# A change to a kernel

A Trainium2 kernel in Tile. Each change is traced through the code before it is run; then its result is given, and at the end why.

## The inputs

From the reference program:

~~~python
kernel_name = 'mk_adj_resnorm_d2_adj_512_2eb7de'
def setup_inputs(seed: int = 0):
    np.random.seed(seed)
    _w = jnp.asarray
    def _rec_inputs():
        import jax
        import jax.numpy as jnp
        _gk = jax.random.key(seed)
        x = -0.000929 + 1 * jax.random.normal(jax.random.fold_in(_gk, 1), (32, 512, 512), jnp.float32)
        _a = jax.random.bernoulli(jax.random.fold_in(_gk, 2), 0.03125, (512, 512))
        adj = _a.astype(jnp.int32)
        return x, adj
    x, adj = _rec_inputs()
    def _L0_gnn_setup():
        import jax, jax.numpy as jnp
        import numpy as np
        B, K, DIN, DOUT = (32, 64, 512, 512)
        key = jax.random.key(seed)
        k1, k2, k3, k4 = jax.random.split(key, 4)
        x = jax.random.normal(k1, (B, K, DIN), dtype=jnp.float32)
        adj = jax.random.randint(k2, (K, K), 0, 2, dtype=jnp.int32)
        W = jax.random.normal(k3, (DOUT, 2 * DIN), dtype=jnp.float32) * 0.02
        b = jax.random.normal(k4, (DOUT,), dtype=jnp.float32) * 0.02
        return {'x': x, 'adj': adj, 'W': W, 'b': b}
    _L0_gnn_all = _L0_gnn_setup()
    _L0_gnn_in = {k: v for k, v in _L0_gnn_all.items() if k in ('W', 'b', )}
    del _L0_gnn_all
    def _L1_gnn_setup():
        import jax, jax.numpy as jnp
        import numpy as np
        D_MODEL = 512
        NUM_HEADS = 8
        D_HEAD = D_MODEL // NUM_HEADS
        B, N = (4, 2048)
        key = jax.random.key(seed)
        ks = jax.random.split(key, 10)
        s = 1.0 / np.sqrt(D_MODEL)
        inp = {'h': jax.random.normal(ks[0], (B, N, D_MODEL), dtype=jnp.float32), 'adj': jax.random.randint(ks[1], (N, N), 0, 2, dtype=jnp.int32), 'Wq': jax.random.uniform(ks[2], (D_MODEL, D_MODEL), jnp.float32, -s, s), 'bq': jax.random.uniform(ks[3], (D_MODEL,), jnp.float32, -s, s), 'Wk': jax.random.uniform(ks[4], (D_MODEL, D_MODEL), jnp.float32, -s, s), 'bk': jax.random.uniform(ks[5], (D_MODEL,), jnp.float32, -s, s), 'Wv': jax.random.uniform(ks[6], (D_MODEL, D_MODEL), jnp.float32, -s, s), 'bv': jax.random.uniform(ks[7], (D_MODEL,), jnp.float32, -s, s), 'Wo': jax.random.uniform(ks[8], (D_MODEL, D_MODEL), jnp.float32, -s, s), 'bo': jax.random.uniform(ks[9], (D_MODEL,), jnp.float32, -s, s)}
        return inp
    _L1_gnn_all = _L1_gnn_setup()
    _L1_gnn_in = {k: v for k, v in _L1_gnn_all.items() if k in ('Wq', 'bq', 'Wk', 'bk', 'Wv', 'bv', 'Wo', 'bo', )}
    del _L1_gnn_all
    return {
        "x": x,
        "adj": adj,
        "L0_gnn_W": _L0_gnn_in["W"],
        "L0_gnn_b": _L0_gnn_in["b"],
        "L1_gnn_Wq": _L1_gnn_in["Wq"],
        "L1_gnn_bq": _L1_gnn_in["bq"],
        "L1_gnn_Wk": _L1_gnn_in["Wk"],
        "L1_gnn_bk": _L1_gnn_in["bk"],
        "L1_gnn_Wv": _L1_gnn_in["Wv"],
        "L1_gnn_bv": _L1_gnn_in["bv"],
        "L1_gnn_Wo": _L1_gnn_in["Wo"],
        "L1_gnn_bo": _L1_gnn_in["bo"],
    }
~~~

## The kernel

This version passes the check below.

~~~python
from contextlib import ExitStack
from types import SimpleNamespace
import concourse.bass as bass
import concourse.tile as tile
from concourse import mybir
from concourse.masks import make_identity
from concourse._compat import with_exitstack
FT = mybir.dt.float32
FR = mybir.dt.float32r
BF = mybir.dt.bfloat16
I32 = mybir.dt.int32
AF = mybir.ActivationFunctionType
OP = mybir.AluOpType
AX = mybir.AxisListType
P = 128
H = 8
EPS = 1e-5
BIG = 1e30
SAFE = 1e18
@with_exitstack
def gnn_attention_kernel(
    ctx: ExitStack,
    tc: tile.TileContext,
    x: bass.AP,
    adj: bass.AP,
    wiT: bass.AP,
    wjT: bass.AP,
    b0: bass.AP,
    wqT: bass.AP,
    bq: bass.AP,
    wkT: bass.AP,
    bk: bass.AP,
    wvT: bass.AP,
    bv: bass.AP,
    woT: bass.AP,
    bo: bass.AP,
    out: bass.AP,
):
    nc = tc.nc
    B, N, D = x.shape
    NC = N // P
    DC = D // P
    HP = H // 2
    HD = D // H
    Q = N // 2
    QSCALE = HD ** -0.5
    assert N == 512 and D == 512 and HD == 64
    const = ctx.enter_context(tc.tile_pool(name="const", bufs=1))
    psum = ctx.enter_context(tc.tile_pool(name="psum", bufs=2, space=bass.MemoryType.PSUM))
    dram = ctx.enter_context(tc.tile_pool(name="dram", bufs=1, space=bass.MemoryType.DRAM))
    ctx.enter_context(tc.manual_schedule())
    fast = ctx.enter_context(ExitStack())
    pools = SimpleNamespace(work=fast.enter_context(tc.tile_pool(name="work", bufs=2)))
    def work(shape, name, bufs, dtype=FT):
        return pools.work.tile(shape, dtype, name=name, bufs=bufs)
    def big():
        return work([P, 4, N], "big", 6)
    def mm_tile(bank):
        return psum.tile([P, 512], FT, name="mm" + bank, bufs=1)
    def ov_tile():
        return psum.tile([P, 512], FT, name="ov", bufs=2)
    def sc_tile():
        return psum.tile([P, 2, N], FT, name="sc", bufs=2)
    def turn_tile():
        return sc_tile()[:, 0, :]
    XT, XD, AX_T, HT, MV = {}, {}, {}, {}, {}
    QT, KT, V, OT = {}, {}, {}, {}
    TX, TA, TH, TO = {}, {}, {}, {}
    def rows(ap):
        return ap.rearrange("(c p) d -> p c d", p=P)
    def load_x(b):
        XT[b] = work([P, NC, D], "xh", 3)
        nc.sync.dma_start(XT[b], rows(x[b]))
    def load_row(name, src):
        t = const.tile([P, D], FT, name=name)
        nc.gpsimd.dma_start(t, bass.AP(tensor=src.tensor, offset=src.offset, ap=[[0, P], [1, D]]))
        return t
    def load_col(name, src):
        t = const.tile([P, DC], FT, name=name)
        nc.gpsimd.dma_start(t, src)
        return t
    def load_w(t, src, eng):
        eng.dma_start(t, rows(src))
        return t
    adj_i = work([P, NC, N], "big", 6, I32)
    nc.sync.dma_start(adj_i, rows(adj))
    wo = work([P, NC, D], "xh", 3)
    load_x(0)
    W = {}
    W["wj"] = load_w(big(), wjT, nc.scalar)
    W["wi"] = load_w(big(), wiT, nc.scalar)
    W["wv"] = load_w(work([P, NC, D], "v", 2), wvT, nc.sync)
    W["wq"] = load_w(work([P, NC, D], "v", 2), wqT, nc.scalar)
    ident = const.tile([P, P], FT, name="ident")
    make_identity(nc, ident)
    ones = const.tile([P, P], FT, name="ones")
    nc.gpsimd.memset(ones, 1.0)
    mhalf = const.tile([P, 1], FT, name="mhalf")
    nc.gpsimd.memset(mhalf, -0.5)
    b0_r = load_row("b0_r", b0)
    bo_r = load_row("bo_r", bo)
    bq_c = load_col("bq_c", bq)
    bk_c = load_col("bk_c", bk)
    bv_c = const.tile([P, DC], FT, name="bv_c")
    nc.gpsimd.dma_start(bv_c, bv.rearrange("(c p) -> p c", p=P))
    nc.gpsimd.tensor_scalar(bq_c, bq_c, QSCALE, 1.0, op0=OP.mult, op1=OP.mult)
    adj_f = big()
    nc.vector.tensor_copy(adj_f, adj_i)
    def turned(adj_f, t):
        for jc in range(NC):
            pt = turn_tile()
            for ic in range(NC):
                nc.tensor.transpose(pt[:, ic * P:(ic + 1) * P], adj_f[:, ic, jc * P:(jc + 1) * P], ident)
            nc.scalar.copy(t[:, jc, :], pt)
        return t
    adjT = turned(adj_f, big())
    W["wk"] = load_w(big(), wkT, nc.sync)
    W["wo"] = load_w(wo, woT, nc.sync)
    load_x(1)
    deg_c = const.tile([P, NC], FT, name="deg_c")
    nc.vector.reduce_sum(deg_c, adj_f, axis=AX.X)
    deg_r = const.tile([P, N], FT, name="deg_r")
    pd = mm_tile("a")
    for jc in range(NC):
        nc.tensor.matmul(pd, ones, adjT[:, jc, :], start=(jc == 0), stop=(jc == NC - 1))
    nc.scalar.copy(deg_r, pd)
    told = const.tile([P, B * HP + 1], FT, name="told")
    adjR = const.tile([P, NC, N], FR, name="adjR")
    nc.scalar.copy(adjR, adjT)
    SPLIT = {}
    def split(b, dc):
        xs = XT[b][:, :, dc * P:(dc + 1) * P]
        hi = work([P, NC, P], "xhi", 2, FR)
        lo = work([P, NC, P], "xlo", 2, FR)
        nc.scalar.copy(hi, xs)
        nc.gpsimd.tensor_sub(lo, xs, hi.bitcast(FT))
        SPLIT[b, dc] = (hi, lo)
    def ahead(b):
        split(b, 0)
        split(b, 1)
    ahead(0)
    RING = 12
    WS = {}
    def ring_tile():
        return work([P, 2, Q], "ring", RING)
    def combine(name, eng):
        w = W[name]
        if name == "wq":
            nc.scalar.mul(w, w, QSCALE)
        a11, a12, a21, a22 = [w[:, 2 * j:2 * j + 2, Q * i:Q * i + Q] for i in range(2) for j in range(2)]
        s1, s2, s3, s4, n22 = [ring_tile() for _ in range(5)]
        eng.tensor_tensor(s1, a21, a22, op=OP.add)
        eng.tensor_tensor(s2, s1, a11, op=OP.subtract)
        eng.tensor_tensor(s4, a12, s2, op=OP.subtract)
        eng.tensor_tensor(s3, a11, a21, op=OP.subtract)
        nc.scalar.mul(n22, a22, -1.0)
        for i, t in ((1, a11), (2, a12), (6, s2), (7, s3), (4, n22), (5, s1), (3, s4)):
            WS[name, i] = dram.tile([P, 2, Q], FT, name=f"{name}_{i}")
            nc.sync.dma_start(WS[name, i], t)
    KEYS, TILES = [], []
    ring = SimpleNamespace(used=0)
    def prefetch():
        while len(TILES) < min(len(KEYS), ring.used + RING):
            t = ring_tile()
            nc.sync.dma_start(t, WS[KEYS[len(TILES)]])
            TILES.append(t)
    def take(key):
        t = TILES[ring.used]
        assert KEYS[ring.used] == key
        ring.used += 1
        return t
    def ln_stats(mv, y):
        st = work([P, 6], "st", 4)
        nc.vector.bn_stats(st, y)
        nc.vector.bn_aggr(mv[:, 0:2], st)
        nc.gpsimd.tensor_scalar(mv[:, 2:3], mv[:, 1:2], EPS, 1.0, op0=OP.add, op1=OP.mult)
        nc.gpsimd.tensor_tensor(mv[:, 3:4], mv[:, 2:3], mhalf, OP.pow)
        nc.gpsimd.tensor_scalar(mv[:, 4:5], mv[:, 0:1], mv[:, 3:4], -1.0, op0=OP.mult, op1=OP.mult)
    def ln_apply(mv, y):
        nc.scalar.activation(y, y, AF.Identity, bias=mv[:, 4:5], scale=mv[:, 3:4])
    def stats(b, half):
        for ic in range(2 * half, 2 * half + 2):
            MV[b, ic] = work([P, 5], "mv", 12)
            ln_stats(MV[b, ic], XT[b][:, ic, :])
    def apply(b, half):
        for ic in range(2 * half, 2 * half + 2):
            ln_apply(MV.pop((b, ic)), XT[b][:, ic, :])
    def l0_gather(b, dc, adjT=None):
        xt = XT[b]
        if dc == 0:
            XD[b] = big()
            AX_T[b] = big()
        pt = turn_tile()
        for jc in range(NC):
            nc.tensor.transpose(pt[:, jc * P:(jc + 1) * P], xt[:, jc, dc * P:(dc + 1) * P], ident)
        nc.vector.tensor_mul(XD[b][:, dc, :], pt, deg_r)
        pm = mm_tile("b")
        if adjT is None:
            parts = SPLIT.pop((b, dc))
            for w in range(2):
                for jc in range(NC):
                    nc.tensor.matmul(pm, parts[w][:, jc, :], adjR[:, jc, :],
                                     start=(w == 0 and jc == 0), stop=(w == 1 and jc == NC - 1))
        else:
            for jc in range(NC):
                nc.tensor.matmul(pm, xt[:, jc, dc * P:(dc + 1) * P], adjT[:, jc, :],
                                 start=(jc == 0), stop=(jc == NC - 1))
        nc.scalar.copy(AX_T[b][:, dc, :], pm)
        if adjT is None and dc + 2 < DC:
            split(b, dc + 2)
    def base(b, half):
        for ic in range(2 * half, 2 * half + 2):
            y = XT[b][:, ic, :]
            nc.vector.scalar_tensor_tensor(y, b0_r, deg_c[:, ic:ic + 1], y, op0=OP.mult, op1=OP.add)
    def l0_norm(b, ic):
        y = XT[b][:, ic, :]
        if ic == 0:
            HT[b] = big()
        pt = turn_tile()
        for dc in range(DC):
            nc.tensor.transpose(pt[:, dc * P:(dc + 1) * P], y[:, dc * P:(dc + 1) * P], ident)
        nc.scalar.copy(HT[b][:, :, ic * P:(ic + 1) * P], pt.rearrange("p (c i) -> p c i", c=DC))
    def add_bo(b, half):
        for ic in range(2 * half, 2 * half + 2):
            y = XT[b][:, ic, :]
            nc.gpsimd.tensor_add(y, y, bo_r)
    def quarter(src, j, n):
        return src[:, 2 * j:2 * j + 2, Q * n:Q * n + Q]
    def ot_quarter(b):
        return lambda j, n: OT[b, j][:, :, Q * n:Q * n + Q]
    def combos(T, b, quarters, which, part=None):
        if b not in T:
            T[b] = big().rearrange("p t (c i) -> p t c i", c=2)
        c = slice(0, Q) if part is None else slice(part * P, part * P + P)
        t1, t2, t3, t4 = [T[b][:, i, :, c] for i in range(4)]
        b11, b12, b21, b22 = [quarters(j, n)[:, :, c] for j in range(2) for n in range(2)]
        for i in which:
            dst, p, q = {1: (t1, b12, b11), 2: (t2, b22, t1), 3: (t3, b22, b12), 4: (t4, t2, b21)}[i]
            nc.gpsimd.tensor_tensor(dst, p, q, op=OP.subtract)
    GROUP = {1: "X", 2: "X", 6: "Y", 7: "Y", 4: "Y", 5: "Z", 3: "Z"}
    OPEN = {}
    NAMES = {"l0": ("wi", "wj"), "pj": ("wo",), "v": ("wv",), "q": ("wq",), "k": ("wk",)}
    def sources(kind, b):
        if kind == "l0":
            return [(lambda j, n: quarter(XD[b], j, n), TX[b] if b in TX else None),
                    (lambda j, n: quarter(AX_T[b], j, n), TA[b] if b in TA else None)]
        if kind == "pj":
            return [(ot_quarter(b), TO[b] if b in TO else None)]
        return [(lambda j, n: quarter(HT[b], j, n), TH[b] if b in TH else None)]
    def piece(kind, b, i, bank):
        g = GROUP[i]
        first = (kind, b, g) not in OPEN
        if first:
            OPEN[kind, b, g] = mm_tile(bank)
        pm = OPEN[kind, b, g]
        terms = []
        for name, (quarters, T) in zip(NAMES[kind], sources(kind, b)):
            a = {1: (0, 0), 2: (1, 0), 3: (1, 1)}.get(i)
            terms.append((take((name, i)), quarters(*a) if a else T[:, {5: 0, 6: 1, 7: 2, 4: 3}[i]]))
        for c in range(2):
            for n, (w, t) in enumerate(terms):
                for kc in range(2):
                    cut = slice(c * P, (c + 1) * P)
                    lhs, rhs = (w[:, kc, cut], t[:, kc, :]) if kind in "qk" else (t[:, kc, cut], w[:, kc, :])
                    nc.tensor.matmul(pm[:, c * Q:(c + 1) * Q], lhs, rhs, start=first,
                                     stop=(kc == 1 and n == len(terms) - 1), skip_group_check=True)
                    first = False
        prefetch()
        pm = pm.rearrange("p (c i) -> p c i", c=2)
        if i == 1:
            p1 = OPEN[kind, b, "p1"] = work([P, 2, Q], "p1", 3)
            nc.scalar.copy(p1, pm)
        p1 = OPEN[kind, b, "p1"]
        f, n = {1: (0, 0), 2: (0, 0), 6: (0, 1), 3: (0, 1), 4: (1, 0), 7: (1, 1), 5: (1, 1)}[i]
        if kind in ("l0", "pj"):
            y = XT[b]
            if i == 1:
                for n, f in ((1, 0), (1, 1), (0, 1)):
                    d = quarter(y, n, f)
                    nc.gpsimd.tensor_tensor(d, d, p1, op=OP.add)
            else:
                d = quarter(y, n, f)
                nc.vector.tensor_tensor(d, d, pm, op=OP.add)
        elif kind == "v":
            if i == 1:
                V[b] = work([P, NC, D], "v", 2)
            d = quarter(V[b], n, f)
            if i == 2:
                nc.scalar.copy(d, pm)
            elif i in (6, 7, 4):
                nc.vector.tensor_tensor(d, pm, p1, op=OP.add)
            elif i != 1:
                nc.vector.tensor_tensor(d, d, pm, op=OP.add)
        else:
            T, bias = (QT, bq_c) if kind == "q" else (KT, bk_c)
            if i != 1 and (b, f) not in T:
                T[b, f] = work([P, 2, N], kind, 3)
            if i in (6, 7):
                nc.vector.tensor_tensor(T[b, f][:, :, Q * n:Q * n + Q], pm, p1, op=OP.add)
            elif i != 1:
                for c in range(2):
                    d = T[b, f][:, c, Q * n:Q * n + Q]
                    bc = bias[:, 2 * f + c:2 * f + c + 1]
                    if i == 2:
                        nc.scalar.activation(d, pm[:, c, :], AF.Identity, bias=bc, scale=1.0)
                    else:
                        o = p1[:, c, :] if i == 4 else d
                        nc.vector.scalar_tensor_tensor(d, pm[:, c, :], bc, o, op0=OP.add, op1=OP.add)
    E, ES, PV, RL = {}, {}, {}, {}
    def scores(b, hp, kc):
        ps = sc_tile()
        for s in range(2):
            r = slice(s * HD, (s + 1) * HD)
            nc.tensor.matmul(ps[:, s, :], KT[b, hp // 2][r, hp % 2, kc * P:(kc + 1) * P],
                             QT[b, hp // 2][r, hp % 2, :], start=True, stop=True)
        e = E[kc] = work([P, 2, N], "e", 4)
        nc.scalar.activation(ps, ps, AF.Exp)
        nc.vector.tensor_tensor(e, ps, edge[:, kc:kc + 1, :].to_broadcast([P, 2, N]), op=OP.mult)
    def presum(hp, half):
        if half == 0:
            ES[hp] = work([P, 2, N], "es", 1)
            nc.gpsimd.tensor_add(ES[hp], E[0], E[1])
        else:
            for kc in (2, 3):
                nc.vector.tensor_add(ES[hp], ES[hp], E[kc])
    def values(b, hp, half):
        if half == 0:
            PV[hp] = ov_tile()
        for kc in range(2 * half, 2 * half + 2):
            for s in range(2):
                c0 = hp * P + s * HD
                nc.tensor.matmul(PV[hp][s * HD:(s + 1) * HD, :], V[b][:, kc, c0:c0 + HD], E[kc][:, s, :],
                                 start=(kc == 0), stop=(kc == NC - 1))
    def sums(b, hp):
        pl = ov_tile()
        for s in range(2):
            nc.tensor.matmul(pl[s * HD:(s + 1) * HD, :], ones[:, :HD], ES[hp][:, s, :], start=True, stop=True)
        RL[hp] = (pl, work([P, N], "rl", 1))
    def invert(b, hp, part):
        pl, rl = RL[hp]
        c = slice(part * P, (part + 1) * P)
        nc.vector.reciprocal(rl[:, c], pl[:, c])
    def tell(b, hp):
        pl, rl = RL[hp]
        j = b * HP + hp
        nc.vector.tensor_tensor_reduce(pl, pl, rl, 1.0, 0.0, OP.add, OP.add, told[:, j:j + 1])
    def scale(b, hp):
        if hp % 2 == 0:
            OT[b, hp // 2] = work([P, 2, N], "oT", 3)
        nc.vector.tensor_mul(OT[b, hp // 2][:, hp % 2, :], PV[hp], RL[hp][1])
    def rest(b, hp):
        return [(invert, b, hp, c) for c in range(4)] + [(tell, b, hp), (scale, b, hp)]
    def store(b):
        nc.sync.dma_start(rows(out[b]), XT.pop(b))
    PC, TR, GA = 1.73, 0.44, 1.9
    FLUSH = (0.0, None)
    def z(f, *a):
        return (0.0, f, *a)
    def pc(kind, b, i, bank):
        return (2 * PC if kind == "l0" else PC, piece, kind, b, i, bank)
    ORDER = (1, 2, 6, 7, 4, 5, 3)
    ALONE = ((1, "a"), (6, "b"), (2, "a"), (7, "b"), (5, "a"), (4, "b"), (3, "a"))
    def phase_a(n):
        g = [(TR + GA, l0_gather, n, dc) for dc in range(DC)] if n < B else []
        k = [pc("k", n - 1, i, "a") for i in ORDER[2:]] if n > 0 else []
        res = []
        for i in range(max(len(g), len(k))):
            res += k[i:i + 1] + g[i:i + 1]
            if i == 1 and g:
                res += [z(combos, TX, n, lambda j, m: quarter(XD[n], j, m), (1,)),
                        z(combos, TA, n, lambda j, m: quarter(AX_T[n], j, m), (1,))]
        if g:
            res += [z(combos, TX, n, lambda j, m: quarter(XD[n], j, m), (2,)),
                    z(combos, TA, n, lambda j, m: quarter(AX_T[n], j, m), (2,)),
                    z(base, n, 0),
                    z(combos, TX, n, lambda j, m: quarter(XD[n], j, m), (3, 4)),
                    z(combos, TA, n, lambda j, m: quarter(AX_T[n], j, m), (3, 4)),
                    z(base, n, 1)]
        return res
    def project(m, i):
        res = [pc("pj", m, i, "b")]
        if i == 1:
            res = [z(combos, TO, m, ot_quarter(m), (1,))] + res
        if i == 2:
            res = [FLUSH] + res + [z(combos, TO, m, ot_quarter(m), (2, 3, 4))]
        return res
    def phase_b(n):
        m = n - 2
        if n >= B:
            res = []
            for i, bank in ALONE:
                if i == 6:
                    res += [FLUSH, z(combos, TO, m, ot_quarter(m), (1, 2, 3, 4))]
                res.append(pc("pj", m, i, bank))
            return res + [z(stats, m, 0), z(stats, m, 1), z(apply, m, 0), z(apply, m, 1), z(store, m)]
        if m < 0:
            res = []
            for i, bank in ALONE:
                res.append(pc("l0", n, i, bank))
                if i == 4:
                    res += [z(stats, n, 0)]
            return res + [z(apply, n, 0), z(stats, n, 1)]
        res = []
        for i in ORDER:
            res.append(pc("l0", n, i, "a"))
            if i == 4:
                res.append(z(stats, n, 0))
            if i == 5:
                res.append(z(stats, m, 0))
            if i == 3:
                res.append(z(stats, n, 1))
            res += project(m, i)
            if i == 4:
                res.append(z(apply, n, 0))
            if i == 3:
                res.append(z(apply, m, 0))
        return res
    def phase_c(n):
        m = n - 2
        norm = [(TR, l0_norm, n, ic) for ic in range(NC)]
        h = lambda j, i: quarter(HT[n], j, i)
        res = [norm[0], norm[1], z(apply, n, 1), z(add_bo, n, 0), pc("v", n, 1, "a")]
        if m >= 0:
            res += [z(stats, m, 1)]
        res += [pc("q", n, 1, "b"), pc("v", n, 2, "a"), pc("q", n, 2, "b")]
        if m >= 0:
            res += [z(apply, m, 1)]
        res += [norm[2], z(combos, TH, n, h, (1, 2), 0), pc("k", n, 1, "a"), norm[3], z(combos, TH, n, h, (1, 2), 1),
                z(combos, TH, n, h, (3, 4), 0), z(combos, TH, n, h, (3, 4), 1), z(add_bo, n, 1), pc("k", n, 2, "a")]
        if m >= 0:
            res += [z(store, m)]
        for i in ORDER[2:]:
            res += [pc("v", n, i, "a"), pc("q", n, i, "b")]
            if i == 4 and n + 1 < B and n > 0:
                res += [z(load_x, n + 1)]
        if n + 1 < B:
            res += [z(ahead, n + 1)]
        return res
    PERIODS = [phase_a(0) + phase_b(0) + phase_c(0) + phase_a(1)]
    PERIODS += [phase_b(n) + phase_c(n) + phase_a(n + 1) for n in range(1, B)]
    PERIODS += [phase_b(B) if B > 1 else [], phase_b(B + 1)]
    for f in sum(PERIODS, []):
        if f[1] is piece:
            KEYS.extend((name, f[4]) for name in NAMES[f[2]])
    def run(f):
        f[1](*f[2:])
    combine("wj", nc.gpsimd)
    combine("wi", nc.vector)
    edge = const.tile([P, NC, N], BF, name="edge")
    nc.vector.tensor_scalar(edge, adjT, 0.0, None, op0=OP.not_equal)
    nc.vector.tensor_tensor(adj_f, adjT, adjR.bitcast(FT), op=OP.not_equal)
    nc.vector.reduce_sum(told[:, B * HP:], adj_f.rearrange("p c i -> p (c i)"), axis=AX.X)
    nc.vector.tensor_scalar(told[:, B * HP:], told[:, B * HP:], 2.0 * SAFE, None, op0=OP.mult)
    combine("wv", nc.gpsimd)
    combine("wq", nc.vector)
    combine("wk", nc.gpsimd)
    pd = mm_tile("b")
    bv_w = work([P, DC, P], "big", 6)
    for dc in range(DC):
        nc.vector.tensor_scalar(bv_w[:, dc, :], ones, bv_c[:, dc:dc + 1], None, op0=OP.mult)
        nc.tensor.matmul(pd, bv_w[:, dc, :], W["wo"][:, dc, :], start=(dc == 0), stop=(dc == DC - 1))
    nc.vector.tensor_add(bo_r, bo_r, pd)
    combine("wo", nc.vector)
    prefetch()
    for f in PERIODS[0]:
        run(f)
    STEPS = 2 * HP
    for n in range(1, B + 2):
        b = n - 1
        todo = PERIODS[n]
        total, done, at = sum(f[0] for f in todo), 0.0, 0
        extra = []
        for step in range(STEPS):
            if b < B:
                hp, half = divmod(step, 2)
                scores(b, hp, 2 * half)
                scores(b, hp, 2 * half + 1)
                if step > 0:
                    ph, phalf = divmod(step - 1, 2)
                    values(b, ph, phalf)
                    if phalf == 1:
                        sums(b, ph)
                        extra = rest(b, ph)
            if step == 0 and b > 0:
                values(b - 1, HP - 1, 1)
                sums(b - 1, HP - 1)
                extra = rest(b - 1, HP - 1)
            late = [(presum, hp, half)] if b < B else []
            while at < len(todo) and done < total * (step + 1) / STEPS - 1e-6:
                if todo[at] is FLUSH:
                    while extra:
                        g = extra.pop(0)
                        g[0](*g[1:])
                else:
                    run(todo[at])
                done += todo[at][0]
                at += 1
                if todo[at - 1][0] > 0.0:
                    for g in late + (extra if step == 0 else extra[:1]):
                        g[0](*g[1:])
                    late, extra = [], [] if step == 0 else extra[1:]
            for g in late + extra:
                g[0](*g[1:])
            extra = []
        for f in todo[at:]:
            if f is not FLUSH:
                run(f)
    tot = const.tile([P, 1], FT, name="tot")
    nc.vector.reduce_sum(tot, told, axis=AX.X)
    pd = mm_tile("a")
    nc.tensor.matmul(pd[:, 0:1], ones, tot, start=True, stop=True)
    nc.vector.tensor_scalar(tot, pd[:, 0:1], SAFE, None, op0=OP.is_lt)
    again = const.tile([P, 1], I32, name="again")
    nc.vector.tensor_scalar(again, tot, -1.0, 1.0, op0=OP.mult, op1=OP.add)
    fast.close()
    flag = nc.values_load(again[0:1, 0:1], min_val=0, max_val=1)
    with tc.If(flag > 0), tc.tile_pool(name="general", bufs=1) as pools.work:
        wi, wj, wv, wq, wk, wo = [load_w(work([P, DC, D], f"w{i}", 1), src, nc.sync)
                                  for i, src in enumerate((wiT, wjT, wvT, wqT, wkT, woT))]
        adj_i = work([P, NC, N], "big", 6, I32)
        nc.sync.dma_start(adj_i, rows(adj))
        adj_f = big()
        nc.vector.tensor_copy(adj_f, adj_i)
        adj_t = turned(adj_f, work([P, NC, N], "adj_t", 1))
        bias_m = work([P, NC, N], "bias_m", 1)
        nc.vector.tensor_scalar(bias_m, adj_i, 0.0, -BIG, op0=OP.is_equal, op1=OP.mult)
        any_c = work([P, NC], "any_c", 1)
        nan_c = work([P, NC], "nan_c", 1)
        nc.vector.reduce_max(any_c, bias_m, axis=AX.X)
        nc.vector.tensor_scalar(any_c, any_c, 0.0, None, op0=OP.is_equal)
        nc.vector.reciprocal(nan_c, any_c)
        nc.vector.tensor_scalar(nan_c, nan_c, 0.0, None, op0=OP.mult)
        def product(terms):
            pm = mm_tile("a")
            for i, (lhs, rhs) in enumerate(terms):
                nc.tensor.matmul(pm, lhs, rhs, start=(i == 0), stop=(i == len(terms) - 1))
            return pm
        with tc.For_i(0, B, 1) as b:
            g = "general"
            xt = XT[g] = work([P, NC, D], "xh", 1)
            nc.sync.dma_start(xt, x[bass.ds(b, 1)].rearrange("o (c p) d -> p (o c) d", p=P))
            for dc in range(DC):
                l0_gather(g, dc, adj_t)
            base(g, 0)
            base(g, 1)
            for ic in range(NC):
                c = slice(ic * P, (ic + 1) * P)
                pm = product([(src[:, dc, c], w[:, dc, :]) for src, w in ((XD[g], wi), (AX_T[g], wj)) for dc in range(DC)])
                nc.vector.tensor_add(xt[:, ic, :], xt[:, ic, :], pm)
            for half in range(2):
                stats(g, half)
                apply(g, half)
            for ic in range(NC):
                l0_norm(g, ic)
            for half in range(2):
                add_bo(g, half)
            V[g] = work([P, NC, D], "v", 1)
            for ic in range(NC):
                c = slice(ic * P, (ic + 1) * P)
                nc.vector.tensor_copy(V[g][:, ic, :], product([(HT[g][:, dc, c], wv[:, dc, :]) for dc in range(DC)]))
            for hp in range(HP):
                c = slice(hp * P, (hp + 1) * P)
                qt, kt = work([P, N], "q", 1), work([P, N], "k", 1)
                for t, w, bias, by in ((qt, wq, bq_c, QSCALE), (kt, wk, bk_c, 1.0)):
                    pm = product([(w[:, dc, c], HT[g][:, dc, :]) for dc in range(DC)])
                    nc.scalar.activation(t, pm, AF.Identity, bias=bias[:, hp:hp + 1], scale=by)
                OT[g, hp] = work([P, N], "oT", HP)
                for qb in range(NC):
                    ps = sc_tile()
                    pr = work([P, 2, N], "pr", 1)
                    sm = work([P, 8], "sm", 1)
                    pT = work([P, 2, NC, P], "pT", 1)
                    for s in range(2):
                        r = slice(s * HD, (s + 1) * HD)
                        nc.tensor.matmul(ps[:, s, :], qt[r, qb * P:(qb + 1) * P], kt[r, :], start=True, stop=True)
                    for s in range(2):
                        nc.vector.tensor_tensor_reduce(pr[:, s, :], ps[:, s, :], bias_m[:, qb, :], 1.0, -3.0e38,
                                                       OP.add, OP.max, sm[:, s:s + 1])
                    nc.vector.tensor_scalar(sm[:, 2:4], sm[:, 0:2], -1.0, nan_c[:, qb:qb + 1],
                                            op0=OP.mult, op1=OP.add)
                    for s in range(2):
                        nc.scalar.activation(pr[:, s, :], pr[:, s, :], AF.Exp, bias=sm[:, 2 + s:3 + s], scale=1.0,
                                             accum_out=sm[:, 4 + s:5 + s])
                    nc.vector.reciprocal(sm[:, 6:8], sm[:, 4:6])
                    for s in range(2):
                        nc.vector.tensor_scalar(pr[:, s, :], pr[:, s, :], sm[:, 6 + s:7 + s], None, op0=OP.mult)
                        pt = mm_tile("b")
                        for kc in range(NC):
                            nc.tensor.transpose(pt[:, kc * P:(kc + 1) * P], pr[:, s, kc * P:(kc + 1) * P], ident)
                        nc.vector.tensor_copy(pT[:, s].rearrange("p c i -> p (c i)"), pt)
                    pm = ov_tile()
                    for kc in range(NC):
                        for s in range(2):
                            c0 = hp * P + s * HD
                            nc.tensor.matmul(pm[s * HD:(s + 1) * HD, :P], V[g][:, kc, c0:c0 + HD], pT[:, s, kc, :],
                                             start=(kc == 0), stop=(kc == NC - 1))
                    nc.scalar.copy(OT[g, hp][:, qb * P:(qb + 1) * P], pm[:, :P])
            for ic in range(NC):
                c = slice(ic * P, (ic + 1) * P)
                pm = product([(OT[g, hp][:, c], wo[:, hp, :]) for hp in range(HP)])
                nc.vector.tensor_add(xt[:, ic, :], xt[:, ic, :], pm)
            for half in range(2):
                stats(g, half)
                apply(g, half)
            nc.sync.dma_start(out[bass.ds(b, 1)].rearrange("o (c p) d -> p (o c) d", p=P), XT.pop(g))
def kernel(**inputs):
    import numpy as _np
    import concourse.bacc as _bacc
    import concourse.tile as _tile
    from concourse import mybir as _mybir
    from concourse.bass_utils import run_bass_kernel_spmd as _run
    a = {k: _np.asarray(v) for k, v in inputs.items()}
    D = a["x"].shape[-1]
    W = a["L0_gnn_W"]
    laid = {
        "x": a["x"],
        "adj": a["adj"],
        "wiT": W[:, :D].T,
        "wjT": W[:, D:].T,
        "b0": a["L0_gnn_b"],
        "wqT": a["L1_gnn_Wq"].T,
        "bq": a["L1_gnn_bq"].reshape(-1, 128).T,
        "wkT": a["L1_gnn_Wk"].T,
        "bk": a["L1_gnn_bk"].reshape(-1, 128).T,
        "wvT": a["L1_gnn_Wv"].T,
        "bv": a["L1_gnn_bv"],
        "woT": a["L1_gnn_Wo"].T,
        "bo": a["L1_gnn_bo"],
    }
    nc = _bacc.Bacc("TRN2", target_bir_lowering=False, num_devices=1)
    arrays, args = {}, []
    for name, v in laid.items():
        v = _np.ascontiguousarray(v)
        arrays[f"in_{name}_dram"] = v
        args.append(nc.dram_tensor(f"in_{name}_dram", v.shape, _mybir.dt.from_np(v.dtype), kind="ExternalInput").ap())
    args.append(nc.dram_tensor("out_0_dram", a["x"].shape, _mybir.dt.float32, kind="ExternalOutput").ap())
    with _tile.TileContext(nc) as tc:
        gnn_attention_kernel(tc, *args)
    r = _run(nc, [arrays], core_ids=[0])
    return r.results[0]["out_0_dram"]
~~~

## The check

Each version is built for the chip and then run in the instruction-level simulator with its race detector on. The run must end, and the outputs must be finite and agree with the reference within bounds. A version can fail by a data race, a semaphore race, a deadlock, NaN or inf, wrong values, a read of memory that it has not written, or a refusal by the build. The simulator fills memory that was never written with NaN and refuses most reads of bytes that still belong to an earlier tile. Tile gives a tile its slot at its first write; tiles of one tag take their slots in the order in which the code first writes them, while other ready work may be reordered; a deadlock over slots is found when the kernel is built.

## Change 1, to the kernel above

~~~diff
--- before.py
+++ after.py
@@ -83,29 +83,30 @@
         eng.dma_start(t, rows(src))
         return t
     adj_i = work([P, NC, N], "big", 6, I32)
-    nc.sync.dma_start(adj_i, rows(adj))
+    for ic in range(NC):
+        nc.sync.dma_start(adj_i[:, ic, :], adj[ic * P:(ic + 1) * P, :])
     wo = work([P, NC, D], "xh", 3)
     load_x(0)
-    W = {}
-    W["wj"] = load_w(big(), wjT, nc.scalar)
-    W["wi"] = load_w(big(), wiT, nc.scalar)
-    W["wv"] = load_w(work([P, NC, D], "v", 2), wvT, nc.sync)
-    W["wq"] = load_w(work([P, NC, D], "v", 2), wqT, nc.scalar)
     ident = const.tile([P, P], FT, name="ident")
     make_identity(nc, ident)
     ones = const.tile([P, P], FT, name="ones")
     nc.gpsimd.memset(ones, 1.0)
     mhalf = const.tile([P, 1], FT, name="mhalf")
     nc.gpsimd.memset(mhalf, -0.5)
+    W = {}
+    W["wj"] = load_w(big(), wjT, nc.sync)
+    W["wi"] = load_w(big(), wiT, nc.sync)
+    W["wv"] = load_w(work([P, NC, D], "v", 2), wvT, nc.sync)
+    W["wq"] = load_w(work([P, NC, D], "v", 2), wqT, nc.sync)
     b0_r = load_row("b0_r", b0)
     bo_r = load_row("bo_r", bo)
     bq_c = load_col("bq_c", bq)
     bk_c = load_col("bk_c", bk)
     bv_c = const.tile([P, DC], FT, name="bv_c")
     nc.gpsimd.dma_start(bv_c, bv.rearrange("(c p) -> p c", p=P))
-    nc.gpsimd.tensor_scalar(bq_c, bq_c, QSCALE, 1.0, op0=OP.mult, op1=OP.mult)
     adj_f = big()
-    nc.vector.tensor_copy(adj_f, adj_i)
+    for ic in range(NC):
+        nc.vector.tensor_copy(adj_f[:, ic, :], adj_i[:, ic, :])
     def turned(adj_f, t):
         for jc in range(NC):
             pt = turn_tile()
@@ -117,8 +118,6 @@
     W["wk"] = load_w(big(), wkT, nc.sync)
     W["wo"] = load_w(wo, woT, nc.sync)
     load_x(1)
-    deg_c = const.tile([P, NC], FT, name="deg_c")
-    nc.vector.reduce_sum(deg_c, adj_f, axis=AX.X)
     deg_r = const.tile([P, N], FT, name="deg_r")
     pd = mm_tile("a")
     for jc in range(NC):
@@ -126,7 +125,9 @@
     nc.scalar.copy(deg_r, pd)
     told = const.tile([P, B * HP + 1], FT, name="told")
     adjR = const.tile([P, NC, N], FR, name="adjR")
-    nc.scalar.copy(adjR, adjT)
+    nc.vector.tensor_copy(adjR, adjT)
+    deg_c = const.tile([P, NC], FT, name="deg_c")
+    nc.vector.reduce_sum(deg_c, adj_f, axis=AX.X)
     SPLIT = {}
     def split(b, dc):
         xs = XT[b][:, :, dc * P:(dc + 1) * P]
@@ -139,24 +140,32 @@
         split(b, 0)
         split(b, 1)
     ahead(0)
+    edge = const.tile([P, NC, N], BF, name="edge")
+    def graph_forms():
+        nc.vector.tensor_tensor(adj_f, adjT, adjR.bitcast(FT), op=OP.not_equal)
+        nc.vector.reduce_sum(told[:, B * HP:], adj_f.rearrange("p c i -> p (c i)"), axis=AX.X)
+        nc.vector.tensor_scalar(told[:, B * HP:], told[:, B * HP:], 2.0 * SAFE, None, op0=OP.mult)
+        nc.vector.tensor_scalar(edge, adjT, 0.0, None, op0=OP.not_equal)
     RING = 12
     WS = {}
     def ring_tile():
         return work([P, 2, Q], "ring", RING)
     def combine(name, eng):
         w = W[name]
-        if name == "wq":
-            nc.scalar.mul(w, w, QSCALE)
         a11, a12, a21, a22 = [w[:, 2 * j:2 * j + 2, Q * i:Q * i + Q] for i in range(2) for j in range(2)]
-        s1, s2, s3, s4, n22 = [ring_tile() for _ in range(5)]
+        s1, s2, s3, s4, n22 = [t[:, c].rearrange("p (c i) -> p c i", c=2)
+                               for t in [work([P, 2, N], "e", 4) for _ in range(3)] for c in range(2)][:5]
         eng.tensor_tensor(s1, a21, a22, op=OP.add)
         eng.tensor_tensor(s2, s1, a11, op=OP.subtract)
         eng.tensor_tensor(s4, a12, s2, op=OP.subtract)
         eng.tensor_tensor(s3, a11, a21, op=OP.subtract)
         nc.scalar.mul(n22, a22, -1.0)
-        for i, t in ((1, a11), (2, a12), (6, s2), (7, s3), (4, n22), (5, s1), (3, s4)):
+        for i, t in ((6, s2), (7, s3), (4, n22), (5, s1), (3, s4)):
             WS[name, i] = dram.tile([P, 2, Q], FT, name=f"{name}_{i}")
             nc.sync.dma_start(WS[name, i], t)
+    for name, src in (("wi", wiT), ("wj", wjT), ("wv", wvT), ("wq", wqT), ("wk", wkT), ("wo", woT)):
+        WS[name, 1] = rows(src)[:, 0:2, 0:Q]
+        WS[name, 2] = rows(src)[:, 2:4, 0:Q]
     KEYS, TILES = [], []
     ring = SimpleNamespace(used=0)
     def prefetch():
@@ -314,7 +323,7 @@
             nc.tensor.matmul(ps[:, s, :], KT[b, hp // 2][r, hp % 2, kc * P:(kc + 1) * P],
                              QT[b, hp // 2][r, hp % 2, :], start=True, stop=True)
         e = E[kc] = work([P, 2, N], "e", 4)
-        nc.scalar.activation(ps, ps, AF.Exp)
+        nc.scalar.activation(ps, ps, AF.Exp, scale=QSCALE)
         nc.vector.tensor_tensor(e, ps, edge[:, kc:kc + 1, :].to_broadcast([P, 2, N]), op=OP.mult)
     def presum(hp, half):
         if half == 0:
@@ -352,6 +361,7 @@
         return [(invert, b, hp, c) for c in range(4)] + [(tell, b, hp), (scale, b, hp)]
     def store(b):
         nc.sync.dma_start(rows(out[b]), XT.pop(b))
+    STEPS = 2 * HP
     PC, TR, GA = 1.73, 0.44, 1.9
     FLUSH = (0.0, None)
     def z(f, *a):
@@ -366,7 +376,9 @@
         res = []
         for i in range(max(len(g), len(k))):
             res += k[i:i + 1] + g[i:i + 1]
-            if i == 1 and g:
+            if n == 0 and i == 3:
+                res += [z(graph_forms)]
+            if i == (3 if n == 0 else 1) and g:
                 res += [z(combos, TX, n, lambda j, m: quarter(XD[n], j, m), (1,)),
                         z(combos, TA, n, lambda j, m: quarter(AX_T[n], j, m), (1,))]
         if g:
@@ -386,16 +398,12 @@
         return res
     def phase_b(n):
         m = n - 2
-        if n >= B:
-            res = []
-            for i, bank in ALONE:
-                if i == 6:
-                    res += [FLUSH, z(combos, TO, m, ot_quarter(m), (1, 2, 3, 4))]
-                res.append(pc("pj", m, i, bank))
-            return res + [z(stats, m, 0), z(stats, m, 1), z(apply, m, 0), z(apply, m, 1), z(store, m)]
         if m < 0:
             res = []
             for i, bank in ALONE:
+                if n == 0:
+                    res += [z(combine, *f) for f in {6: (("wv", nc.vector),), 2: (("wq", nc.vector),),
+                                                     5: (("wk", nc.vector),)}.get(i, ())]
                 res.append(pc("l0", n, i, bank))
                 if i == 4:
                     res += [z(stats, n, 0)]
@@ -412,106 +420,135 @@
             res += project(m, i)
             if i == 4:
                 res.append(z(apply, n, 0))
-            if i == 3:
-                res.append(z(apply, m, 0))
         return res
     def phase_c(n):
         m = n - 2
         norm = [(TR, l0_norm, n, ic) for ic in range(NC)]
         h = lambda j, i: quarter(HT[n], j, i)
-        res = [norm[0], norm[1], z(apply, n, 1), z(add_bo, n, 0), pc("v", n, 1, "a")]
+        res = [norm[0], norm[1], z(apply, n, 1), pc("v", n, 1, "a"), pc("q", n, 1, "b")]
         if m >= 0:
             res += [z(stats, m, 1)]
-        res += [pc("q", n, 1, "b"), pc("v", n, 2, "a"), pc("q", n, 2, "b")]
+        if n == 0:
+            res += [z(combine, "wo", nc.vector), z(fold)]
+        res += [norm[2], norm[3], z(combos, TH, n, h, (1, 2)), pc("v", n, 2, "a"), pc("q", n, 2, "b"),
+                pc("k", n, 1, "a"), z(combos, TH, n, h, (3, 4)), z(add_bo, n, 0), z(add_bo, n, 1), pc("k", n, 2, "a")]
         if m >= 0:
-            res += [z(apply, m, 1)]
-        res += [norm[2], z(combos, TH, n, h, (1, 2), 0), pc("k", n, 1, "a"), norm[3], z(combos, TH, n, h, (1, 2), 1),
-                z(combos, TH, n, h, (3, 4), 0), z(combos, TH, n, h, (3, 4), 1), z(add_bo, n, 1), pc("k", n, 2, "a")]
-        if m >= 0:
-            res += [z(store, m)]
+            res += [z(apply, m, 0), z(apply, m, 1), z(store, m)]
         for i in ORDER[2:]:
             res += [pc("v", n, i, "a"), pc("q", n, i, "b")]
-            if i == 4 and n + 1 < B and n > 0:
+            if i == 5 and n + 1 < B and n > 0:
                 res += [z(load_x, n + 1)]
         if n + 1 < B:
             res += [z(ahead, n + 1)]
         return res
+    def fold():
+        pd = mm_tile("b")
+        bv_w = work([P, DC, P], "big", 6)
+        for dc in range(DC):
+            nc.vector.tensor_scalar(bv_w[:, dc, :], ones, bv_c[:, dc:dc + 1], None, op0=OP.mult)
+            nc.tensor.matmul(pd, bv_w[:, dc, :], W["wo"][:, dc, :], start=(dc == 0), stop=(dc == DC - 1))
+        nc.vector.tensor_add(bo_r, bo_r, pd)
+    def by_steps(todo):
+        total, done, at, res = sum(f[0] for f in todo), 0.0, 0, []
+        for step in range(STEPS):
+            res.append([])
+            while at < len(todo) and (done < total * (step + 1) / STEPS - 1e-6 or step == STEPS - 1):
+                res[-1].append(todo[at])
+                done += todo[at][0]
+                at += 1
+        return res
+    def last_steps():
+        m = B - 2
+        p = [pc("pj", m, i, bank) for i, bank in ALONE]
+        c = [z(combos, TO, m, ot_quarter(m), (1, 2)), z(combos, TO, m, ot_quarter(m), (3, 4))]
+        own = [(4 * GA, last_part, hp, 0) for hp in range(3)]
+        return [[z(last_load), p[0], FLUSH] + c, [p[1], p[2]], [p[3], p[4]], [p[5], p[6], z(stats, m, 0), z(stats, m, 1)],
+                [FLUSH, own[0], z(apply, m, 0), z(apply, m, 1), z(store, m)], [own[1]], [FLUSH, own[2]], []]
+    def run(f):
+        f[1](*f[2:])
+    ACC = {}
+    def last_load():
+        W["wo"] = load_w(work([P, NC, D], "xh", 3), woT, nc.sync)
+    def last_part(hp, half):
+        if hp == 0:
+            if half == 0:
+                ACC[0], ACC[1] = mm_tile("a"), mm_tile("b")
+            else:
+                t = sc_tile()
+                ACC[2], ACC[3] = t[:, 0, :], t[:, 1, :]
+        for ic in range(2 * half, 2 * half + 2):
+            nc.tensor.matmul(ACC[ic], OT[B - 1, hp // 2][:, hp % 2, ic * P:(ic + 1) * P], W["wo"][:, hp, :],
+                             start=(hp == 0), stop=(hp == HP - 1))
+    def last_rows(ic):
+        y = XT[B - 1][:, ic, :]
+        nc.vector.tensor_add(y, y, ACC[ic])
+        MV["last", ic] = work([P, 5], "mv", 12)
+        ln_stats(MV["last", ic], y)
+        ln_apply(MV["last", ic], y)
+        nc.sync.dma_start(rows(out[B - 1])[:, ic, :], y)
+    def flags():
+        nc.vector.reduce_sum(tot, told, axis=AX.X)
+        pd = ov_tile()
+        nc.tensor.matmul(pd[:, 0:1], ones, tot, start=True, stop=True)
+        nc.vector.tensor_scalar(tot, pd[:, 0:1], SAFE, None, op0=OP.is_lt)
+        nc.vector.tensor_scalar(again, tot, -1.0, 1.0, op0=OP.mult, op1=OP.add)
     PERIODS = [phase_a(0) + phase_b(0) + phase_c(0) + phase_a(1)]
-    PERIODS += [phase_b(n) + phase_c(n) + phase_a(n + 1) for n in range(1, B)]
-    PERIODS += [phase_b(B) if B > 1 else [], phase_b(B + 1)]
-    for f in sum(PERIODS, []):
+    PERIODS += [by_steps(phase_b(n) + phase_c(n) + phase_a(n + 1)) for n in range(1, B)]
+    PERIODS += [last_steps()]
+    for f in PERIODS[0] + [f for p in PERIODS[1:] for todo in p for f in todo]:
         if f[1] is piece:
             KEYS.extend((name, f[4]) for name in NAMES[f[2]])
-    def run(f):
-        f[1](*f[2:])
+    tot = const.tile([P, 1], FT, name="tot")
+    again = const.tile([P, 1], I32, name="again")
     combine("wj", nc.gpsimd)
     combine("wi", nc.vector)
-    edge = const.tile([P, NC, N], BF, name="edge")
-    nc.vector.tensor_scalar(edge, adjT, 0.0, None, op0=OP.not_equal)
-    nc.vector.tensor_tensor(adj_f, adjT, adjR.bitcast(FT), op=OP.not_equal)
-    nc.vector.reduce_sum(told[:, B * HP:], adj_f.rearrange("p c i -> p (c i)"), axis=AX.X)
-    nc.vector.tensor_scalar(told[:, B * HP:], told[:, B * HP:], 2.0 * SAFE, None, op0=OP.mult)
-    combine("wv", nc.gpsimd)
-    combine("wq", nc.vector)
-    combine("wk", nc.gpsimd)
-    pd = mm_tile("b")
-    bv_w = work([P, DC, P], "big", 6)
-    for dc in range(DC):
-        nc.vector.tensor_scalar(bv_w[:, dc, :], ones, bv_c[:, dc:dc + 1], None, op0=OP.mult)
-        nc.tensor.matmul(pd, bv_w[:, dc, :], W["wo"][:, dc, :], start=(dc == 0), stop=(dc == DC - 1))
-    nc.vector.tensor_add(bo_r, bo_r, pd)
-    combine("wo", nc.vector)
     prefetch()
     for f in PERIODS[0]:
         run(f)
-    STEPS = 2 * HP
-    for n in range(1, B + 2):
+    for n in range(1, B + 1):
         b = n - 1
-        todo = PERIODS[n]
-        total, done, at = sum(f[0] for f in todo), 0.0, 0
         extra = []
         for step in range(STEPS):
-            if b < B:
-                hp, half = divmod(step, 2)
-                scores(b, hp, 2 * half)
-                scores(b, hp, 2 * half + 1)
-                if step > 0:
-                    ph, phalf = divmod(step - 1, 2)
-                    values(b, ph, phalf)
-                    if phalf == 1:
-                        sums(b, ph)
-                        extra = rest(b, ph)
-            if step == 0 and b > 0:
+            hp, half = divmod(step, 2)
+            scores(b, hp, 2 * half)
+            scores(b, hp, 2 * half + 1)
+            if step > 0:
+                ph, phalf = divmod(step - 1, 2)
+                values(b, ph, phalf)
+                if phalf == 1:
+                    sums(b, ph)
+                    extra = rest(b, ph)
+            elif b > 0:
                 values(b - 1, HP - 1, 1)
                 sums(b - 1, HP - 1)
                 extra = rest(b - 1, HP - 1)
-            late = [(presum, hp, half)] if b < B else []
-            while at < len(todo) and done < total * (step + 1) / STEPS - 1e-6:
-                if todo[at] is FLUSH:
-                    while extra:
-                        g = extra.pop(0)
+            late = [(presum, hp, half)]
+            for f in PERIODS[n][step]:
+                if f is FLUSH:
+                    some = len(extra)
+                else:
+                    run(f)
+                    some = 0 if f[0] == 0.0 else len(extra) if step == 0 else max(1, round(f[0] / PC))
+                if some:
+                    for g in late + extra[:some]:
                         g[0](*g[1:])
-                else:
-                    run(todo[at])
-                done += todo[at][0]
-                at += 1
-                if todo[at - 1][0] > 0.0:
-                    for g in late + (extra if step == 0 else extra[:1]):
-                        g[0](*g[1:])
-                    late, extra = [], [] if step == 0 else extra[1:]
+                    late, extra = [], extra[some:]
             for g in late + extra:
                 g[0](*g[1:])
             extra = []
-        for f in todo[at:]:
-            if f is not FLUSH:
-                run(f)
-    tot = const.tile([P, 1], FT, name="tot")
-    nc.vector.reduce_sum(tot, told, axis=AX.X)
-    pd = mm_tile("a")
-    nc.tensor.matmul(pd[:, 0:1], ones, tot, start=True, stop=True)
-    nc.vector.tensor_scalar(tot, pd[:, 0:1], SAFE, None, op0=OP.is_lt)
-    again = const.tile([P, 1], I32, name="again")
-    nc.vector.tensor_scalar(again, tot, -1.0, 1.0, op0=OP.mult, op1=OP.add)
+    values(B - 1, HP - 1, 1)
+    sums(B - 1, HP - 1)
+    for hp in range(HP - 1):
+        last_part(hp, 1)
+    for g in rest(B - 1, HP - 1):
+        if g[0] is not tell:
+            g[0](*g[1:])
+    for ic in range(2):
+        last_part(HP - 1, ic)
+    tell(B - 1, HP - 1)
+    for ic in range(NC):
+        last_rows(ic)
+    flags()
     fast.close()
     flag = nc.values_load(again[0:1, 0:1], min_val=0, max_val=1)
     with tc.If(flag > 0), tc.tile_pool(name="general", bufs=1) as pools.work:
@@ -530,6 +567,8 @@
         nc.vector.tensor_scalar(any_c, any_c, 0.0, None, op0=OP.is_equal)
         nc.vector.reciprocal(nan_c, any_c)
         nc.vector.tensor_scalar(nan_c, nan_c, 0.0, None, op0=OP.mult)
+        bq_s = work([P, DC], "bq_s", 1)
+        nc.vector.tensor_scalar(bq_s, bq_c, QSCALE, None, op0=OP.mult)
         def product(terms):
             pm = mm_tile("a")
             for i, (lhs, rhs) in enumerate(terms):
@@ -561,7 +600,7 @@
             for hp in range(HP):
                 c = slice(hp * P, (hp + 1) * P)
                 qt, kt = work([P, N], "q", 1), work([P, N], "k", 1)
-                for t, w, bias, by in ((qt, wq, bq_c, QSCALE), (kt, wk, bk_c, 1.0)):
+                for t, w, bias, by in ((qt, wq, bq_s, QSCALE), (kt, wk, bk_c, 1.0)):
                     pm = product([(w[:, dc, c], HT[g][:, dc, :]) for dc in range(DC)])
                     nc.scalar.activation(t, pm, AF.Identity, bias=bias[:, hp:hp + 1], scale=by)
                 OT[g, hp] = work([P, N], "oT", HP)
~~~

### Trace

**1. The diff in order.**
- Loads: `adj` arrives in four row blocks; weight loads move to `nc.sync`; `bq_c` is no longer scaled; `adj_f` is copied per block.
- `deg_c` moves down; `adjR` is written by `nc.vector`; `edge` and the `told` column move into `graph_forms`.
- `combine` uses three "e" tiles instead of five "ring" tiles and no longer stores keys 1 and 2; `WS[name, 1]` and `WS[name, 2]` become views of the inputs.
- `scores` applies `scale=QSCALE` in the Exp; the general branch gains `bq_s`.
- The schedule: `combine` of wv, wq, wk goes into `phase_b(0)`; `combine` of wo and `fold` (tag "mmb", tag "big") go into `phase_c(0)`; `add_bo`, `apply`, `store`, `load_x` shift; `by_steps`, `last_steps`, `last_part`, `last_rows` and `flags` replace the two final periods.

**2. Adjacency blocks.** Does each block land where `rows(adj)` put it? `adj[ic * P:(ic + 1) * P, :]` is chunk `c = ic` of `"(c p) d -> p c d"`, so trips 0, 1 and 3 cover rows 0-127, 128-255 and 384-511. The per-block `tensor_copy` covers the same slices.

**3. Scaling of q.** Is QSCALE applied exactly once? `wq` and `bq_c` are now unscaled, so `QT` is the raw projection and `activation(ps, ps, AF.Exp, scale=QSCALE)` scales the logits. The Trainium skill's ScalarE page gives `func(scale * in + bias)`. The general branch uses `by = QSCALE` with `bq_s = bq_c * QSCALE`. Both are right.

**4. `combine` views and keys.** `t[:, c]` is [128, 512], rearranged to [128, 2, 256], the shape of `a11`. Three tiles give six halves and five are used; the sixth is neither read nor stored. `WS[name, 1]` is rows 0:2, columns 0:256, which equals `a11` (i=0, j=0); `WS[name, 2]` is 2:4, 0:256, which equals `a12` (i=0, j=1). The values match.

**5. Does `prefetch` meet a key that does not exist yet?** Keys 0-13 are wi/wj in ALONE order, 14-19 are (wv,1), (wq,1), (wv,2), (wq,2), (wk,1), (wk,2), and 20 on are (wv,6), (wq,6) and so forth. The first call takes keys 0-11, after both combines. After the seventh l0 piece `used` is 14 and the limit 26, reaching (wq,4); wv, wq and wk were combined before pieces 6, 2 and 5. The wo keys first occur in period 2, after `z(combine, "wo", nc.vector)`. No KeyError arises.

**6. "e" slots in `combine`.** wj takes e tiles 1-3, wi 4-6, wv 7-9. Tile 5 needs a slot whose stores were issued on `nc.sync` earlier, and those stores depend only on earlier work. The wv stores stand behind the prefetch of l0 piece 1, which needs only that piece's matmuls. Every wait points backwards.

**7. "big" slots.** The order is adj_i, wj, wi, adj_f, adjT, wk, XD[0], AX_T[0], TX[0], TA[0], HT[0], bv_w, TH[0]. TA[0] needs one of the first six to be free; `graph_forms`, the last reader of `adj_f` and `adjT`, runs before the combos because both conditions are now `i == 3` and `graph_forms` is appended first. bv_w comes after `combine("wk")`. At TA[1] the live tiles are HT[0], TH[0], XD[1], AX_T[1] and TX[1], five of six, with bv_w's slot spare. Enough slots exist.

**8. PSUM "mm" tags around `fold`.** Both are made by `psum.tile([P, 512], FT, name="mm" + bank, bufs=1)`, one slot each. Who holds "mmb" when `fold` runs? For n = 0, m = -2, the new `phase_c` begins:

`norm[0], norm[1], z(apply, n, 1), pc("v", n, 1, "a"), pc("q", n, 1, "b")`

then `z(combine, "wo", nc.vector), z(fold)`, then `norm[2], norm[3], z(combos, ...), pc("v", n, 2, "a"), pc("q", n, 2, "b")`.

Piece q,1: `GROUP[1]` is "X", ("q", 0, "X") is not in `OPEN`, so `OPEN["q", 0, "X"] = mm_tile("b")`, and eight... by loop count, c in 2 × one term × kc in 2 gives four matmuls, not eight, written into it. Piece q,2: `GROUP[2]` is also "X", so `first` is False and four more matmuls accumulate into that same tile, which ScalarE then reads with bias `bq_c`.

**9. What `fold` does in between.** It runs `pd = mm_tile("b")` and four matmuls with `start=(dc == 0)` into it. That tile's first write needs the only "mmb" slot. The slot belongs to the q X tile until its last accessor, the `activation` of piece q,2, is done. That activation needs the q,2 matmuls, which are issued on TensorE after `fold`'s matmuls.

The cycle is: `fold` matmul 0 waits for the release of the q X tile; the release waits for piece q,2; piece q,2 stands behind `fold` matmul 0 on TensorE.

**10. Can anything break the cycle?** Could the scheduler hoist q,2 ahead of `fold`? The body runs under `tc.manual_schedule()`, so the written order is what the engines receive. The skill's TensorE page says matmuls start and complete in program order, with only weight loads pulled ahead. Could bank "b" be a second slot? `bufs=1` closes that. In the passing version `pd = mm_tile("b")` was used before `PERIODS[0]`, with no piece open. The move into `phase_c(0)` after `pc("q", n, 1, "b")` is what places it inside an open group. "mma" is likewise held by v,X at that point, but `fold` does not touch it.

**11. The tail, briefly.** `last_part` takes "mma" and "mmb" at step 4, after all seven pj pieces of step 0 to 3, so those tiles are free. `ACC[2]`, `ACC[3]` are the two banks of one "sc" tile after the last `scores`. OT[31,0] first half is scaled in step 2, the second by the FLUSH of step 4 or the extras of step 4, before `own[1]`. The third "xh" tile for wo follows `store(29)`. `flags` takes an "ov" tile after `scale`, and `told` column 127 is written by `tell` before it. Nothing fails here.

**12. Weighing.** The arithmetic, keys, e and big slots and the tail hold. The one fault is certain in the written order: `fold` requests the single "mmb" slot while the q X group is open between pieces 1 and 2. It is a wait cycle over a slot, and the build looks for exactly that. The forecast is a deadlock found at build, with a small remainder for the scheduler reordering q,2 ahead of `fold`.

Verdict before the run: it deadlocks (chance of passing: 5 in 100).

### Result

The version deadlocked.

~~~text
DeadlockException: Deadlock detected!
Tile mmb_547 (needed by I-550, InstMatmult from kernel.py::449) is waiting for a slot of tag 'mmb' (without tag= or offset=, a tile's tag is its name) of pool 'psum' (bufs=1); all of that tag's slots are held by mmb_520.
Tile ring_577 (needed by I-578, InstDMACopy from kernel.py::174) is waiting for a slot of tag 'ring' (without tag= or offset=, a tile's tag is its name) of pool 'work' (bufs=12); all of that tag's slots are held by ring_389, ring_391, ring_402, ring_404, ring_434, ring_436, ring_447, ring_449, ring_474, ring_476, ring_515, ring_525.
If the tiles on a line above must be live at the same time, raise bufs= for their tag or give some of them another tag.
  line 676, in kernel: with _tile.TileContext(nc) as tc:
~~~

## Trying a fix

Steps 8 and 9 found it: mmb_547, needed by I-550, is `fold`'s tile, and mmb_520 is the open q X group. The ring_577 wait follows from it. The fold needs a PSUM tile outside the open groups; the idle "ov" tag supplies one without adding a bank.

~~~diff
--- before.py
+++ after.py
@@ -443,5 +443,5 @@
         return res
     def fold():
-        pd = mm_tile("b")
+        pd = ov_tile()
         bv_w = work([P, DC, P], "big", 6)
         for dc in range(DC):
~~~

No "ov" tile is live in period 0, since `values` and `sums` first run in period 1, and the last `tensor_add` of `fold` frees its slot without needing a later piece. The ring load then gets its slot when v,2 has run. The PSUM total stays at eight banks. `add_bo` still follows the fold. The remaining risk is a fault in the rewritten schedule or tail that the build never reached. Chance of passing: 87 in 100.

The patched version passed the check.

The run confirms that neither the "mmb" wait nor the ring wait remains and that the build, race and value checks pass; the patched version was not run on a chip. The patch cures the fault: `fold` stays where the change put it and requests no tile of an open group. It gives up only one "ov" slot during period 0, when no attention tile wants it. The single run covers the one changed line, so that line is tested alone.

## Why change 1 failed

The rule comes from the code and the message: with `bufs=1`, a tile of the same tag, first written between two pieces of one open group, can get its slot only after the closing piece. Here the closing piece's matmuls stand behind the new tile's matmuls on TensorE, so neither can go first.

In the passing kernel `fold`'s lines stood before `PERIODS[0]`, with no piece group open. That position protected them.

On a chip. The build stops while the instructions are being ordered, so no program exists and nothing reaches a chip.

The trace in hindsight. The forecast was right, by the right cause. Steps 8 and 9 decided it: `OPEN["q", 0, "X"]` stays live across `fold`.

Step 7 is loose in "TA[0] needs one of the first six to be free": it is the tenth "big" tile of six slots, so four of the earlier tiles must have been released by then, three of them for XD[0], AX_T[0] and TX[0]. Its closing still holds, since `adj_i`, wj, wi and `adj_f` are done by then. Step 1 is loose in listing `by_steps` among what replaces the two final periods: it divides periods 1 to B - 1 into steps, and `flags` holds the lines that stood after the period loop.

Step 10's "the written order is what the engines receive" guesses at `manual_schedule`, whose definition is not printed; the message shows that no reordering rescued this pair. The trace did not foresee the ring line, a consequence that went away with the first wait. Step 11's tail is unchanged in the patched version, which passed.

To carry over. When a block that takes a PSUM tile is moved into a schedule of pieces, check whether a piece group with the same tag is still open there and how many slots the tag has. With bufs=1 and the engine's order fixed, as by `tc.manual_schedule()` here, a request between two pieces of one group cannot be met if the closing piece comes later on the same engine.
